# A change to a kernel

A Trainium2 kernel in raw Bass. Each change is traced through the code before it is run; then its result is given, and at the end why.

## The inputs

From the reference program:

~~~python
kernel_name = 'mk_lm_tower_d2_tok_ids256_r4_230e69'
~~~

The reference program's inputs, by name, type and shape:

~~~text
x: int32 [2, 1024]
L0_tok_W: float32 [50257, 64]
L0_attn_Wq: float32 [64, 64]
L0_attn_Wkv: float32 [128, 64]
L0_attn_Wproj: float32 [64, 64]
L0_attn_bproj: float32 [64]
L0_ffn_ln1_w: float32 [64]
L0_ffn_ln2_w: float32 [64]
L0_ffn_wq: float32 [64, 64]
L0_ffn_wk: float32 [32, 64]
L0_ffn_wv: float32 [32, 64]
L0_ffn_wo: float32 [64, 64]
L0_ffn_router_w: float32 [8, 64]
L0_ffn_w1: float32 [8, 170, 64]
L0_ffn_w2: float32 [8, 64, 170]
L0_ffn_w3: float32 [8, 170, 64]
L1_attn_u_w: float32 [192, 64]
L1_attn_u_b: float32 [192]
L1_attn_v_w: float32 [192, 64]
L1_attn_v_b: float32 [192]
L1_attn_o_w: float32 [64, 192]
L1_attn_o_b: float32 [64]
L1_attn_t_w: float32 [64, 64]
L1_attn_t_b: float32 [64]
L1_attn_pos_w: float32 [8, 1]
L1_attn_pos_b: float32 [8]
L1_attn_rpe_lw: float32 [3, 8, 8]
L1_attn_rpe_lb: float32 [3, 8]
L1_attn_out_w: float32 [192, 8]
L1_attn_out_b: float32 [192]
L1_ffn_weight: float32 [64, 64]
L1_ffn_bias: float32 [64]
~~~

## The kernel

This version passes the check below. Parts that the changes do not touch are left out, as marked.

~~~python
from contextlib import ExitStack
import numpy as np
import concourse.bass as bass
from concourse import mybir
F32 = mybir.dt.float32
F32R = mybir.dt.float32r
BF16 = mybir.dt.bfloat16
I32 = mybir.dt.int32
ALU = mybir.AluOpType
ACT = mybir.ActivationFunctionType
AXX = mybir.AxisListType.X
P = 128
B, N, C = 2, 1024, 64
NT = N // P
H1 = 8
NH, NKV, HD = 4, 2, 16
NE, HID = 8, 170
NPAIR = NE // 2
REM = HID - P
D1 = 192
R = 8
LAYERS = 3
# ... lines 23 to 29 stand in the diff
CONSTANTS = {n: i + 1 for i, n in enumerate(("geo_zero", "geo_ones", "va1_ones", "va2_zero", "va2_ones", "wst_zero",
                                             "wpc_zero", "k_ones"))}
# ... lines 32 to 38 stand in the diff
TERMS_K = [0, 1, 2, 0, 1, 0]
MROW = 16 * len(TERMS_Q)
KROWS = MROW + 3
TOPK_OFF = float(NE)
LAG = 4
GSLOTS = LAG + 1
ALL_PAIRS = 4 * NPAIR
# ... lines 46 to 50 left out
ROW_CHUNKS = [(hh, i, c) for hh in range(NH) for i in range(NT) for c in range(i // 4 + 1)]
# ... lines 52 to 64 left out
for _n, _w in (("q1", P), ("kv1", 2 * P), ("proj1", P), ("q2", P), ("q2r", P), ("k2", 64), ("k2r", 64), ("v2", 64),
               ("wo2", P), ("v3", 2 * D1), ("u3", 2 * D1), ("o3", 3 * P), ("t3", P), ("w4", P),
               ("bproj", P), ("ub", 2 * D1), ("vb", 2 * D1), ("ob", P), ("tb", P), ("b4", P), ("ln2", P),
# ... lines 68 to 73 left out
for _n, _w in (("lag", 2 * P), ("ones", P), ("l0", P), ("l1", P), ("l2", P), ("pw", 1), ("pb", 1), ("b0", 1), ("b1", 1),
               ("b2", 1), ("outw", NW * D1), ("alt", NM * 2)):
# ... lines 76 to 80 left out
for _n, _w in (("w1", 12 * P), ("w3", 12 * P), ("rt", 8), ("w2m", NE * 64), ("w2r", NPAIR * P), ("ii", 64)):
# ... lines 82 to 84 left out
NSPLIT = ECOLS["rt"][1]
def spread(v, dim, n):
    v = v.unsqueeze(dim)
    shape = list(v.shape)
    shape[dim] = n
    return v.broadcast_to(shape)
def build(nc, idx, emb, pe, wpack, rpack, epack, ident, bfc, rope, tm, tu, tk, scr_q, scr_k, out):
    with ExitStack() as ctx:
        def sb(name, shape, dt=F32):
            return ctx.enter_context(nc.sbuf_tensor(name, shape, dt))
        def sem(name):
            return ctx.enter_context(nc.semaphore(name))
        ps = ctx.enter_context(nc.psum_tensor("ps", [P, 8, 512], F32))
        idx_s = sb("idx_s", [P, NT * B], I32)
        w = sb("w", [P, WTOT])
# ... lines 100 to 106 stand in the diff
        h = sb("h", [P, NT, B, C])
        xc = sb("xc", [P, NT, B, C])
        sq = sb("sq", [P, NT, B, C])
        x1 = sb("x1", [P, NT, B, C])
        xT = sb("xT", [P, N])
        st = sb("st", [P, 12, NT * B])
        rw = sb("rw", [P, 8, NT * B * NE])
        def W(name, lo=0, hi=None):
            a, b = WCOLS[name]
            return w[:, a + lo:(b if hi is None else a + hi)]
        def RP(name):
            a, b = RCOLS[name]
            return rp[:, a:b]
        def E(name, lo=0, hi=None):
            a, b = ECOLS[name]
            return ew[:, a - NSPLIT + lo:(b if hi is None else a + hi) - NSPLIT]
        def EP(piece, name, lo, hi):
# ... lines 124 to 129 stand in the diff
        def plan(region, *parts):
            at, views = 0, []
            for shape, dt in parts:
                cols = int(np.prod(shape)) // (2 if dt == BF16 else 1)
                v = region[:, at:at + cols]
                at += cols
                v = v if dt == F32 else v.bitcast(dt)
                names = ["a", "b", "c", "d"][:len(shape)]
                if len(shape) > 1:
                    v = v.rearrange("p (%s) -> p %s" % (" ".join(names), " ".join(names)),
                                    **dict(zip(names[1:], shape[1:])))
                views.append(v)
            assert at <= region.shape[1], (at, region.shape)
            return views
        qst, kst, yT, pt = plan(arena, ([B * NH, N], BF16), ([B * NKV, N], BF16), ([B, N], F32), ([2, NH, N], F32))
        _, _, _, pieces_q, pieces_k, e_raw = plan(arena, ([B * NH, N], BF16), ([B * NKV, N], BF16), ([B, N], F32),
                                                  ([3, N], BF16), ([3, N], BF16), ([NSPLIT], F32))
        _, _, rope_s, tm_s = plan(arena, ([B * NH, N], BF16), ([B * NKV, N], BF16), ([2, N], F32), ([2, NM, L], F32))
        fhl, sil, gh, wb, zp_ = plan(arena, ([NT, B, P], F32), ([2, 512], F32), ([GSLOTS, 3, 512], F32),
# ... lines 149 to 151 left out
        us, vs, osp, prd = plan(arena, ([NT, 384], F32), ([NT, 384], F32), ([NB * NK, 2, 384], F32), ([4, 2, 384], F32))
        _, yT3 = plan(arena, ([NT, 384], F32), ([NT, 3, P], F32))
        gt2 = sb("gt2", [P, P])
        af = sb("af", [P, NK, 2, NW, D1])
        afx = sb("afx", [P, 2, NW, D1])
        cbd = sb("cbd", [P, 144])
        tmp = sb("tmp", [P, N])
        va2 = sb("va2", [P, NT, B, NKV, 32])
        mrow = sb("mrow", [32, 3, P], BF16)
        mtmp = sb("mtmp", [32, P])
# ... lines 162 to 167 stand in the diff
        share = sb("share", [P, 2 * NSPLIT + B * N])
        pe_s, va1, kf1, qf1, qr, kr_, gt, rh, geo = plan(
# ... lines 170 to 176 stand in the diff
        dve_chain, act_chain, pool_chain = sem("dve_chain"), sem("act_chain"), sem("pool_chain")
        names = {}
        def S(name):
            if name not in names:
                names[name] = sem(name)
            return names[name]
        def mm(o, l, r, start=True, stop=True, **kw):
            return nc.tensor.matmul(o, l, r, start=start, stop=stop, **kw)
        block = ctx.enter_context(nc.Block())
        @block.sync
        def _(sp):
# ... lines 188 to 191 left out
            sp.dma_start(w[:], wpack).then_inc(ld_w, 16)
            sp.dma_start(rope_s[:], rope).then_inc(ld_rope, 16)
            sp.dma_start(bfc_s[:], bfc).then_inc(ld_bf, 16)
            sp.wait_ge(gathered[0], 8 * NT * B)
            sp.wait_ge(gathered[1], 8 * NT * B)
# ... lines 197 to 214 left out
            for s in range(2):
                sp.dma_start(tu_s[:, s], tu[s]).then_inc(ld_u, 16)
# ... lines 217 to 229 left out
        def _(pool):
            def step(ins):
                chain[0] += 1
                ins.then_inc(pool_chain, 1)
                pool.wait_ge(pool_chain, chain[0])
            chain = [0]
            pool.wait_ge(ld_idx, 16)
            for j in range(NT):
                for b in range(B):
                    n = j * B + b
                    nc.gpsimd.indirect_dma_start(
                        xc[:, j, b, :], None, emb,
# ... lines 242 to 248 stand in the diff
            nc.gpsimd.memset(va2[:, :, :, :, HD:HD + 1], 1.0).then_inc(S("constants"), 1)
            nc.gpsimd.memset(wst[:], 0.0).then_inc(S("constants"), 1)
            pool.wait_ge(S("constants"), CONSTANTS["wst_zero"])
# ... lines 252 to 257 stand in the diff
                    n = t * NPAIR + pr
                    pool.wait_ge(S("zpair"), n + 1)
                    z = zacc[b][:, hf * 512:(hf + 1) * 512]
                    if pr == 0:
                        nc.gpsimd.tensor_copy(z, zp_[:, n % 2, :]).then_inc(S("zsum"), 1)
# ... lines 263 to 284 stand in the diff
                for j in range(NT):
                    if j % 4 == 0:
                        pe.wait_ge(ready, values[j // 4])
                    ins = nc.tensor.transpose(ps[:, banks + j // 4, (j % 4) * P:(j % 4 + 1) * P],
                                              src[:, j].rearrange("p b c -> p (b c)"), idt[:])
                    if j % 4 == 3:
                        ins.then_inc(done, 1)
            def projection(x, weights, banks, done):
                for j in range(NT):
                    if j % 4 == 0:
                        pe.wait_ge(S(x + ("_lo", "_hi")[j // 4]), 1)
                    ins = mm(ps[:, banks + j // 4, (j % 4) * P:(j % 4 + 1) * P], xT[:, j * P:(j + 1) * P], W(weights))
                    if j % 4 == 3:
                        ins.then_inc(done, 1)
            def keep_warm(n, bank):
                for _ in range(n):
                    mm(ps[:, bank], ident_b, bfc_s[:, 0:512])
            pe.wait_ge(ld_rp, 16)
            pe.wait_ge(ld_id, 16)
            for i in range(LAYERS + 1):
                pe.wait_ge(S("r_sq"), i + 1)
                mm(ps[:, 0, 0:2 * P], RP("ones"), rh[:, 1]).then_inc(S("r_ss"), 1)
                if i < LAYERS:
                    pe.wait_ge(S("r_act"), i + 1)
                    mm(ps[:, 1, 0:2 * P], RP("l%d" % i), rh[:, 3]).then_inc(S("r_lin"), 1)
# ... lines 310 to 313 left out
            pe.wait_ge(ld_w, 16)
            for c in range(2):
                pe.wait_ge(S(("xT1_lo", "xT1_hi")[c]), 1)
                mm(ps[:, 4 + c], W("q1"), xT[:, c * 512:(c + 1) * 512]).then_inc(S("q1"), 1)
            pe.wait_ge(S("r_act"), LAYERS + 1)
            nc.tensor.transpose(ps[:, 7, 0:P], rh[:, 3, 0:P], idt[:])
            nc.tensor.transpose(ps[:, 7, P:2 * P], rh[:, 3, P:2 * P], idt[:]).then_inc(S("r_T"), 1)
            KVB = (0, 1, 2, 3)
            for j in range(NT):
                mm(ps[:, KVB[j // 2], (j % 2) * 256:(j % 2 + 1) * 256], xT[:, j * P:(j + 1) * P], W("kv1")).then_inc(S("kv1"), 1)
            keep_warm(6, 6)
            pe.wait_ge(S("constants"), CONSTANTS["va1_ones"])
            for j in range(NT):
# ... lines 327 to 329 left out
                ins = mm(ps[:, 6, 0:P + 1], kf1[:, j].rearrange("p b c -> p (b c)"), va1[:, j, 0:P + 1],
# ... lines 331 to 334 left out
            for j in range(NT):
                ins = mm(ps[:, j // 2, (j % 2) * 256:(j % 2) * 256 + 144], qf1[:, j * P:(j + 1) * P], cbd[:])
# ... lines 337 to 342 left out
            pe.wait_ge(S("geo_done"), 2 * NW)
# ... lines 344 to 377 left out
            pe.wait_ge(S("constants"), CONSTANTS["k_ones"])
            pe.wait_ge(S("af_done"), 2 * NK + 2)
            pe.wait_ge(ld_bf, 16)
            def score_rows(b, n):
# ... lines 382 to 385 left out
                bank = row_bank(n)
# ... lines 387 to 393 left out
            def score_cols(b, step_n):
# ... lines 395 to 400 left out
                bank = 2 + 2 * (n % 2)
# ... lines 402 to 410 left out
            def weighted(b, j, c):
# ... lines 412 to 417 left out
                for hh in range(NH):
                    ins = mm(ps[32 * hh:32 * hh + 32, 6 + c, lo - c * 512:512], va2[:, j, b, hh // 2, :],
                             pt[:, j % 2, hh, lo:(c + 1) * 512], start=(j == 0), stop=(j == 4 * c + 3),
                             tile_position=(0, 32 * hh))
# ... lines 422 to 468 left out
            for half in range(2):
                pe.wait_ge(S("fhl"), 2 * half + 2)
                for b in range(B):
                    bank = (0, 4)[b] + half
# ... lines 473 to 502 left out
            def spread_weights(n):
# ... lines 504 to 509 left out
                mm(ps[:, 7], selw(b, pr), wst[:, hf * 512:(hf + 1) * 512]).then_inc(S("wbp"), 1)
            def down_main(n):
# ... lines 512 to 515 left out
                for k in range(2):
                    e = 2 * pr + k
                    mm(ps[64 * k:64 * k + 64, 5 + n % 2], E("w2m", e * 64, (e + 1) * 64), gh[:, n % GSLOTS, k, :], start=True,
                       stop=False, tile_position=(0, 64 * k), skip_group_check=True)
            def down_rest(n):
                pr = order[n][1]
                for k in range(2):
                    r = k ^ (n % 2)
                    ins = mm(ps[64 * k:64 * k + 64, 5 + n % 2], E("w2r", pr * P + 64 * k, pr * P + 64 * k + 64)[64 * r:64 * r + 64],
                             gh[64 * r:64 * r + 64, n % GSLOTS, 2, :], start=False, stop=True,
                             tile_position=(64 * r, 64 * k), skip_group_check=True)
# ... lines 527 to 535 left out
            def experts_out(t):
                b, hf = t // 2, t % 2
                pe.wait_ge(S("zsum"), NPAIR * (t + 1))
                if t == 0:
                    pe.wait_ge(S("silu"), 3 * ALL_PAIRS)
                for j in range(4 * hf, 4 * hf + 4):
                    ins = mm(ps[:, hf, (j % 4) * P + b * 64:(j % 4) * P + b * 64 + 64], zacc[b][:, j * P:(j + 1) * P], E("ii"))
                if b == 1:
                    ins.then_inc(S("moe"), 1)
            order = [(t, pr) for t in range(4) for pr in range(NPAIR)]
            for n, (t, pr) in enumerate(order):
# ... lines 547 to 553 left out
                if n == LAG - 1:
                    pe.wait_ge(S("wpc"), 3)
                    for j in range(NT):
                        ins = mm(ps[0:96, 6 + j // 4, (j % 4) * P:(j % 4 + 1) * P], wpc[:, j].rearrange("p q e -> p (q e)"), ident_b)
                    ins.then_inc(S("wT"), 1)
            experts_out(3)
# ... lines 560 to 598 stand in the diff
                    if n >= 2:
                        pe.wait_ge(S("yT3"), n - 1)
                    for c in range(3):
                        ins = nc.tensor.transpose(ps[:, 4 + n % 2, c * P:(c + 1) * P],
                                                  y3[:, n % 2, c * P:(c + 1) * P], idt[:])
# ... lines 604 to 609 stand in the diff
                        ins = mm(ps[:, 6 + blk, jj * P:(jj + 1) * P], yT3[:, n, c, :], W("o3", c * P, (c + 1) * P),
                                 start=(c == 0), stop=(c == 2))
                ins.then_inc(S("o3"), 1)
# ... lines 613 to 623 stand in the diff
                ins.then_inc(S("inv"), 1)
                if unit >= 1:
                    back_transposes(unit - 1)
            output_projection(0)
            back_transposes(NB * NU - 1)
# ... lines 629 to 636 left out
        def _(act):
            chain = [0]
            def step(ins):
                chain[0] += 1
                ins.then_inc(act_chain, 1)
                act.wait_ge(act_chain, chain[0])
            def evac(bank, done_wait, value, out_sem, scale=None):
                act.wait_ge(done_wait, value)
                if scale is None:
                    nc.scalar.copy(xT[:, 0:512], ps[:, bank]).then_inc(out_sem, 1)
                else:
                    nc.scalar.activation(xT[:, 0:512], ps[:, bank], ACT.Copy, scale=scale).then_inc(out_sem, 1)
# ... lines 649 to 659 left out
            nc.scalar.activation(rh[:, 0], RP("lag"), ACT.Identity, scale=RP("pw"), bias=RP("pb")).then_inc(S("r_h"), 1)
            for i in range(LAYERS):
# ... lines 662 to 664 left out
                nc.scalar.activation(rh[:, 2], ps[:, 0, 0:2 * P], ACT.Sqrt, scale=1.0 / R).then_inc(S("r_rms"), 1)
                act.wait_ge(S("r_lin"), i + 1)
                nc.scalar.activation(rh[:, 0], ps[:, 1, 0:2 * P], ACT.Identity, bias=RP("b%d" % i)).then_inc(S("r_h"), 1)
# ... lines 668 to 671 left out
            nc.scalar.activation(rh[:, 2], ps[:, 0, 0:2 * P], ACT.Sqrt, scale=1.0 / R).then_inc(S("r_rms"), 1)
# ... lines 673 to 691 left out
            def af_copy(n, bank):
                act.wait_ge(S("afp"), n + 1)
                dst = afx[:, 1] if n == 2 * NK else af[:, n // 2, n % 2]
                nc.scalar.copy(dst.rearrange("p d c -> p (d c)").rearrange("p (x c) -> p x c", x=2),
                               ps[:, bank:bank + 2, 0:288]).then_inc(S("af_done"), 1)
# ... lines 697 to 717 left out
            act.wait_ge(S("constants"), CONSTANTS["va2_ones"])
# ... lines 719 to 723 left out
            nc.scalar.copy(afx[:, 0], af[:, 0, 0]).then_inc(S("af_done"), 1)
            for b in range(B):
                for step_n, (j, heads) in enumerate(COL_STEPS):
# ... lines 727 to 730 left out
                    bank = 2 + 2 * (n % 2)
                    if len(heads) == 1:
                        dst = pt[:, j % 2, heads[0], j * P:N]
                        src = ps[:, bank:bank + 2].rearrange("p a t -> p (a t)")[:, j * P:N]
                    else:
                        dst = pt[:, j % 2, heads[0]:heads[1] + 1, j * P:N]
                        src = ps[:, bank:bank + 2, j * P - 512:512]
                    nc.scalar.activation(dst, src, ACT.Exp, scale=HD ** -0.5).then_inc(S("exp_done"), 1)
# ... lines 739 to 743 left out
            squares(2, x1)
# ... lines 745 to 752 left out
            next_function(ACT.Silu)
            for n in range(ALL_PAIRS):
                for n3 in range(3):
# ... lines 756 to 759 left out
                    nc.scalar.activation(sil[:, m % 2], ps[:, m % 2], ACT.Silu).then_inc(S("silu"), 1)
# ... lines 761 to 766 left out
                if n == LAG - 1:
                    act.wait_ge(S("wT"), 1)
                    act.wait_ge(S("constants"), CONSTANTS["wst_zero"])
# ... lines 770 to 774 left out
            next_function(ACT.Silu)
            act.wait_ge(S("T3"), 1)
            nc.scalar.copy(xT[:, 0:L // 2], ps[:, 2, 0:L // 2][:, ::-1]).then_inc(S("xT3_lo"), 1)
            nc.scalar.copy(xT[:, L // 2:L], ps[:, 2, L // 2:L]).then_inc(S("xT3_lo"), 1)
            def y_columns(n):
                act.wait_ge(S("yTp"), n + 1)
# ... lines 781 to 789 stand in the diff
                if unit >= 1:
                    act.wait_ge(S("inv_read"), unit)
                nc.scalar.copy(tmp[:, 0:384], ps[:, 2 * (unit % 2), 0:384]).then_inc(S("inv_even"), 1)
                for k in range(2):
                    if unit >= 1:
                        y_columns(2 * (unit - 1) + k)
            for n in range(2 * NB * NU - 2, 2 * NB * NU):
# ... lines 797 to 800 left out
            nc.scalar.activation(st[:, 3], st[:, 2], ACT.Sqrt, scale=1.0 / D1).then_inc(S("roots"), 1)
            next_function(ACT.Silu)
            for a in range(2):
                act.wait_ge(S("e3"), a + 1)
                v = xc[:, 4 * a:4 * a + 4]
                nc.scalar.activation(v, v, ACT.Silu).then_inc(S("xr"), 1)
# ... lines 807 to 812 left out
        def _(dve):
            V = nc.vector
            chain = [0]
            def step(ins):
                chain[0] += 1
                ins.then_inc(dve_chain, 1)
                dve.wait_ge(dve_chain, chain[0])
            def evac(bank, done_wait, value, out_sem, scale=None):
                dve.wait_ge(done_wait, value)
                if scale is None:
                    V.tensor_copy(xT[:, 512:N], ps[:, bank]).then_inc(out_sem, 1)
                else:
                    V.tensor_scalar(xT[:, 512:N], ps[:, bank], scale, None, ALU.mult).then_inc(out_sem, 1)
            def per_token(v):
                return spread(v, 2, C)
# ... lines 828 to 839 left out
            def square_sums(i):
                for a in range(2):
                    dve.wait_ge(S("squared"), 2 * i + a + 1)
                    step(V.tensor_reduce(hst(1, a), half3(sq, a), AXX, ALU.add))
            def centre(i, var_sem, complete=None):
                for a in range(2):
                    if complete:
                        complete(a)
                    step(V.tensor_reduce(hst(0, a), half3(h, a), AXX, ALU.add))
                    V.scalar_tensor_tensor(out=half3(xc, a), in0=spread(hst(0, a), 2, C), scalar=-1.0 / C, in1=half3(h, a),
                                           op0=ALU.mult, op1=ALU.add).then_inc(S("centred"), 1)
                square_sums(i)
                V.tensor_scalar(st[:, 2], st[:, 1], 1.0 / C, 1e-5, ALU.mult, ALU.add).then_inc(var_sem, 1)
            def scale_rows(dst, src, k, done):
                for a in range(2):
                    V.tensor_tensor(half3(dst, a), half3(src, a), spread(hst(k, a), 2, C), ALU.mult).then_inc(done, 1)
            def add_bank(t, banks, ready):
                def complete(a):
                    dve.wait_ge(ready, a + 1)
                    step(V.tensor_tensor(half2(t, a), half2(t, a), ps[:, banks + a], ALU.add))
                return complete
            def weigh(n):
# ... lines 862 to 865 left out
                V.tensor_tensor(zp_[:, n % 2], ps[:, 5 + n % 2], wb[:, n % 2], ALU.mult).then_inc(S("zpair"), 1)
            dve.wait_ge(ld_rp, 16)
            def square(i):
# ... lines 869 to 871 left out
                V.tensor_tensor(rh[:, 1], rh[:, 0], rh[:, 0], ALU.mult).then_inc(S("r_sq"), 1)
            def normalise(i):
                dve.wait_ge(S("r_rms"), i + 1)
                step(V.tensor_scalar(rh[:, 2], rh[:, 2], 1e-8, None, ALU.add))
                step(V.reciprocal(rh[:, 2], rh[:, 2]))
                V.scalar_tensor_tensor(out=rh[:, 3], in0=rh[:, 0], scalar=0.0, in1=rh[:, 2], op0=ALU.max,
                                       op1=ALU.mult).then_inc(S("r_act"), 1)
# ... lines 879 to 883 left out
            def embed(a):
                if a == 1:
                    normalise(LAYERS - 1)
                dve.wait_ge(gathered[a], 8 * NT * B)
                js = slice(4 * a, 4 * a + 4)
                step(V.tensor_tensor(h[:, js], xc[:, js], spread(pe_s[:, js], 2, B), ALU.add))
# ... lines 890 to 896 left out
            dve.wait_ge(S("xT1_lo"), 1)
            dve.wait_ge(S("xT1_hi"), 1)
            dve.wait_ge(S("q1"), 2)
            qps = ps[:, 4:6].rearrange("p a t -> p (a t)")
            V.tensor_scalar(tmp[:], qps, 0.0, None, ALU.min).then_inc(S("qmin"), 1)
# ... lines 902 to 907 stand in the diff
                V.tensor_tensor(geo[:, 0, :, d * GR:d * GR + R], plus, minus, ALU.add).then_inc(S("geo_done"), 1)
                V.tensor_tensor(geo[:, 1, :, d * GR:d * GR + R], plus, minus, ALU.subtract).then_inc(S("geo_done"), 1)
            kps = ps[:, 0:4].rearrange("p a (g k c) -> p (a g) k c", g=4, k=2)[:, :, 0, :]
            kf3 = kf1.rearrange("p j b c -> p (j b) c")
# ... lines 912 to 915 left out
            for a in range(2):
                g = slice(8 * a, 8 * a + 8)
                dve.wait_ge(S("kexp"), a + 1)
                V.scalar_tensor_tensor(out=kf3[:, g], in0=kps[:, g], scalar=0.0, in1=kf3[:, g], op0=ALU.max,
                                       op1=ALU.add).then_inc(S("kf1"), 1)
            dve.wait_ge(S("qexp"), 1)
            V.scalar_tensor_tensor(out=qf1[:], in0=qps, scalar=0.0, in1=qf1[:], op0=ALU.max, op1=ALU.add).then_inc(S("qf1"), 1)
            dve.wait_ge(S("ctx1"), 1)
            dve.wait_ge(ld_w, 16)
            V.tensor_tensor(cbd[:, 0:P], ps[:, 6, 0:P], W("mask_c"), ALU.mult).then_inc(S("cbd"), 1)
            V.tensor_scalar(cbd[:, P:144], W("mask_k"), ps[:, 6, P:P + 1], None, ALU.mult).then_inc(S("cbd"), 1)
            nd = ps[:, 0:4].rearrange("p a (g x) -> p (a g) x", g=2)
            den = rw[:, 0].rearrange("p (j g) -> p j g", g=16)
            for a in range(2):
# ... lines 930 to 933 left out
                V.tensor_tensor(sq[:, js].rearrange("p j b (g d) -> p j (b g) d", d=8),
                                nd[:, js, 0:P].rearrange("p j (g d) -> p j g d", d=8),
                                spread(den[:, js], 3, 8), ALU.mult).then_inc(S("attn1"), 1)
            step(V.tensor_tensor(h[:].rearrange("p j b c -> p j (b c)"), h[:].rearrange("p j b c -> p j (b c)"),
                                 spread(W("bproj"), 1, NT), ALU.add))
            evac(5, S("T1b"), 2, S("xT1b_hi"))
            centre(1, S("mean_squares"), add_bank(h, 0, S("o1")))
            dve.wait_ge(S("roots"), NORMS["std2"])
            step(V.reciprocal(st[:, 4], st[:, 3]))
# ... lines 943 to 948 stand in the diff
            scale_rows(sq, x1, 7, S("n2"))
            evac(3, S("T2"), 2, S("xT2_hi"), scale=W("ln1"))
            dve.wait_ge(ld_rope, 16)
            dve.wait_ge(S("qk2"), 1)
            step(V.tensor_tensor(qr[:], ps[:, 4:6].rearrange("p a t -> p (a t)"), rope_s[:, 0], ALU.mult))
            dve.wait_ge(S("qk2"), 2)
            V.tensor_tensor(tmp[:], ps[:, 6:8].rearrange("p a t -> p (a t)"), rope_s[:, 1], ALU.mult).then_inc(S("qrot"), 1)
            dve.wait_ge(S("qrot"), 1)
            V.tensor_tensor(qr[:], qr[:], tmp[:], ALU.add).then_inc(S("qrot"), 1)
            dve.wait_ge(S("qrot"), 2)
            dve.wait_ge(S("qk2"), 4)
            step(V.tensor_tensor(kr[:], ps[0:64, 0:2].rearrange("p a t -> p (a t)"), rope_s[0:64, 0], ALU.mult))
            V.tensor_tensor(tmp[0:64], ps[0:64, 2:4].rearrange("p a t -> p (a t)"), rope_s[0:64, 1], ALU.mult).then_inc(S("krot"), 1)
            dve.wait_ge(S("krot"), 1)
            V.tensor_tensor(kr[:], kr[:], tmp[0:64], ALU.add).then_inc(S("qrot"), 1)
            dve.wait_ge(S("qrot"), 3)
            for n, (x, pcs, t) in enumerate(((qr[:], pieces_q, tmp[:]), (kr[:], pieces_k[0:64], qf1[0:64]))):
                dve.wait_ge(S("rounded"), n + 1)
                V.tensor_tensor(t, x, pcs[:, 0], ALU.subtract).then_inc(S("rest"), 1)
            for n, (pcs, t) in enumerate(((pieces_q, tmp[:]), (pieces_k[0:64], qf1[0:64]))):
                dve.wait_ge(S("rounded"), n + 3)
                V.tensor_tensor(pcs[:, 2], t, pcs[:, 1], ALU.subtract).then_inc(S("k_pieces"), 1)
            dve.wait_ge(S("k_pieces"), 2)
            dve.wait_ge(ld_e, 32)
            dve.wait_ge(S("af_done"), 2 * NK + 2)
            V.tensor_copy(e_hi[:], e_raw).then_inc(S("e_split"), 1)
            dve.wait_ge(S("e_split"), 1)
            V.tensor_tensor(e_lo[:], e_raw, e_hi[:].bitcast(F32), ALU.subtract).then_inc(S("e_split"), 1)
            def maxima(b):
                mx = rw[:, b, 0:32]
                m2 = rw[:, 2 + b, 0:32]
                for n, (hh, i, c) in enumerate(ROW_CHUNKS):
# ... lines 981 to 983 left out
                    dst = (mx if c == 0 else m2)[:, hh * NT + i:hh * NT + i + 1]
                    V.tensor_reduce(dst, ps[:, row_bank(n), 0:wd], AXX, ALU.max).then_inc(S("max_read"), 1)
                at = (b + 1) * len(ROW_CHUNKS)
                dve.wait_ge(S("max_read"), at)
# ... lines 988 to 990 left out
                V.tensor_scalar(mx, mx, -1.0, None, ALU.mult).then_inc(S("max_all"), 1)
# ... lines 992 to 994 left out
                bank = 6 if b == 0 else 0
                step(V.tensor_copy(mrow[:, 0], ps[0:32, bank, 0:P]))
                step(V.tensor_tensor(mtmp[:], ps[0:32, bank, 0:P], mrow[:, 0], ALU.subtract))
                step(V.tensor_copy(mrow[:, 1], mtmp[:]))
                V.tensor_tensor(mrow[:, 2], mtmp[:], mrow[:, 1], ALU.subtract).then_inc(S("max_pieces"), 1)
            maxima(0)
            maxima(1)
            def divide(b, js):
# ... lines 1003 to 1006 left out
                V.tensor_tensor(sq[:, js, b, :].rearrange("p j (h d) -> p j h d", d=HD), y[:, :, :, 0:HD],
                                spread(dn, 3, HD), ALU.mult).then_inc(S("yn"), 1)
# ... lines 1009 to 1019 left out
            for a in range(2):
                dve.wait_ge(S("o2"), a + 1)
                V.tensor_tensor(half2(x1, a), half2(x1, a), ps[:, 2 + a], ALU.add).then_inc(S("centred"), 1)
            square_sums(2)
            V.tensor_scalar(st[:, 2], st[:, 1], 1.0 / C, 1e-6, ALU.mult, ALU.add).then_inc(S("mean_squares"), 1)
            dve.wait_ge(S("roots"), NORMS["rms2b"])
            step(V.reciprocal(st[:, 4], st[:, 3]))
            for a in range(2):
# ... lines 1028 to 1032 left out
                V.tensor_tensor(lo, half3(xc, a), hi, ALU.subtract).then_inc(S("fhl"), 1)
# ... lines 1034 to 1043 left out
            V.tensor_tensor(g3(0), lg, each(st[:, 5]), ALU.subtract).then_inc(S("lmax"), 1)
            gates = [0]
            def gate():
# ... lines 1047 to 1052 left out
                V.tensor_tensor(gh[:, n % GSLOTS, n3], ps[:, 2 + m % 3], sil[:, m % 2], ALU.mult).then_inc(S("gated"), 1)
            eidx, enum = (W(k).rearrange("p (g e) -> p g e", e=NE) for k in ("eidx", "enum"))
            dve.wait_ge(S("lexp"), 1)
            step(V.tensor_reduce(st[:, 6], g3(1), AXX, ALU.add))
            step(V.reciprocal(st[:, 6], st[:, 6]))
            step(V.tensor_tensor(g3(2), g3(1), each(st[:, 6]), ALU.mult))
            for k in range(2):
# ... lines 1060 to 1063 left out
                step(V.scalar_tensor_tensor(out=g3(4), in0=g3(4), scalar=-TOPK_OFF, in1=eidx, op0=ALU.mult, op1=ALU.add))
# ... lines 1065 to 1067 left out
                if k == 0:
                    step(V.scalar_tensor_tensor(out=g3(3), in0=g3(5), scalar=-2.0, in1=g3(2), op0=ALU.mult, op1=ALU.add))
                    gate()
            step(V.tensor_tensor(st[:, 7], st[:, 7], st[:, 8], ALU.add))
            step(V.tensor_scalar(st[:, 7], st[:, 7], 1e-9, None, ALU.add))
            gate()
            step(V.reciprocal(st[:, 7], st[:, 7]))
            step(V.tensor_tensor(g3(5), g3(5), g3(6), ALU.add))
            gate()
            step(V.tensor_tensor(g3(5), g3(5), g3(2), ALU.mult))
            step(V.tensor_tensor(g3(7), g3(5), each(st[:, 7]), ALU.mult))
            gate()
            dve.wait_ge(S("constants"), CONSTANTS["wpc_zero"])
# ... lines 1081 to 1084 left out
            step(V.tensor_tensor(r16, w16, pieces_w[0], ALU.subtract))
# ... lines 1086 to 1088 left out
            V.tensor_tensor(pieces_w[2], r16, pieces_w[1], ALU.subtract).then_inc(S("wpc"), 1)
# ... lines 1090 to 1096 left out
            centre(3, S("mean_squares"), add_bank(h, 0, S("moe")))
            dve.wait_ge(S("roots"), NORMS["std3"])
            step(V.reciprocal(st[:, 4], st[:, 3]))
            scale_rows(x1, xc, 4, S("n3"))
# ... lines 1101 to 1142 stand in the diff
            dve.wait_ge(S("uv_silu"), 2 * NT)
            for unit in range(NB * NU):
                dve.wait_ge(S("inv_even"), unit + 1)
                odd = ps[:, 1 + 2 * (unit % 2), 0:384]
                if unit >= 1:
                    dve.wait_ge(S("yTp"), 2 * unit)
                step(V.tensor_tensor(y3[:, 0], tmp[:, 0:384], odd, ALU.add))
                V.tensor_tensor(y3[:, 1], tmp[:, 0:384], odd, ALU.subtract).then_inc(S("inv_read"), 1)
                dve.wait_ge(S("inv_read"), unit + 1)
                at = 4 * (unit // NU) + unit % NU
                V.tensor_tensor(y3[:, 0], y3[:, 0], us[:, at], ALU.mult).then_inc(S("y3"), 1)
                V.tensor_tensor(y3[:, 1], y3[:, 1], us[:, at + NU], ALU.mult).then_inc(S("y3"), 1)
            for a in range(2):
                dve.wait_ge(S("o3"), a + 1)
                V.tensor_tensor(half2(xc, a), half2(xc, a), ps[:, 6 + a], ALU.subtract).then_inc(S("d3"), 1)
            evac(5, S("T3b"), 2, S("xT3b_hi"))
            for a in range(2):
                dve.wait_ge(S("t3"), a + 1)
                V.tensor_tensor(halfj(xc, a), ps[:, a].rearrange("p (j x) -> p j x", j=4), spread(W("tb"), 1, 4),
                                ALU.add).then_inc(S("centred"), 1)
# ... lines 1163 to 1165 left out
            step(V.tensor_scalar(st[:, 3], st[:, 3], 1e-8, None, ALU.add))
            step(V.reciprocal(st[:, 4], st[:, 3]))
            scale_rows(xc, xc, 4, S("e3"))
            def add_branch(a):
                dve.wait_ge(S("xr"), a + 1)
                step(V.tensor_tensor(half2(h, a), half2(h, a), half2(xc, a), ALU.add))
# ... lines 1172 to 1177 left out
            step(V.tensor_tensor(hj, hj, spread(W("b4"), 1, NT), ALU.add))
            for a in range(2):
                dve.wait_ge(S("o4"), a + 1)
                V.tensor_tensor(half2(sq, a), half2(h, a), ps[:, 4 + a], ALU.add).then_inc(S("final"), 1)
# ... lines 1182 to 1211 left out
def kernel(**inputs):
# ... lines 1213 to 1259 left out
    rp = np.zeros((P, RTOT), f32)
# ... lines 1261 to 1263 left out
    groups = P // R
    side = np.arange(L, dtype=f32).reshape(NM, P)
    lag = np.zeros((2 * groups, P), f32)
    lag[:NW * 2 * NM] = np.concatenate([mid + sign * side for mid in (0, L, -L) for sign in (1, -1)])
    rput("lag", np.repeat(lag, R, 0).reshape(2, P, P).transpose(1, 0, 2).reshape(P, 2 * P))
    g = np.arange(P) // R
    rput("ones", (g[:, None] == g[None, :]).astype(f32))
    for i in range(LAYERS):
        bd = np.zeros((P, P), f32)
        for q in range(groups):
            bd[q * R:(q + 1) * R, q * R:(q + 1) * R] = a["L1_attn_rpe_lw"][i].T
# ... lines 1275 to 1278 left out
    ow = np.zeros((NM, 32, NW, D1), f32)
    for d in range(NW):
        ow[:, d * GR:d * GR + R, d] = a["L1_attn_out_w"].T
        ow[:, d * GR + R, d] = a["L1_attn_out_b"]
    rput("outw", ow.reshape(P, NW * D1))
    rput("alt", alt)
    ep = np.zeros((P, ETOT), f32)
    for name, key in (("w1", "L0_ffn_w1"), ("w3", "L0_ffn_w3")):
        src = a[key]
        t = np.zeros((12, P, C), f32)
        for pr in range(NPAIR):
# ... lines 1290 to 1298 left out
    t = np.zeros((P, NPAIR, 2, C), f32)
    for pr in range(NPAIR):
        for k in range(2):
            t[64 * (k ^ pr % 2):64 * (k ^ pr % 2) + REM, pr, k] = w2[2 * pr + k, :, P:].T
# ... lines 1303 to 1309 stand in the diff
    for b in range(B):
        for pr in range(NPAIR):
            for k in range(2):
                for pc in range(3):
                    c0 = 3 * P + (b * NPAIR + pr) * P + 64 * k
                    bfc[32 * pc + b * NE + 2 * pr + k, c0:c0 + 64] = 1.0
    bfc = bfc.astype(ml_dtypes.bfloat16)
    idx = np.ascontiguousarray(a["x"].reshape(B, NT, P).transpose(2, 1, 0).reshape(P, NT * B))
    arrays = {"idx": idx, "emb": np.ascontiguousarray(a["L0_tok_W"]), "pe": positions(), "wpack": wp, "rpack": rp,
              "epack": ep, "ident": np.eye(P, dtype=f32), "bfc": bfc, "rope": rope_tables(), "tm": tm, "tu": tu, "tk": tk}
# ... lines 1320 to 1328 left out
~~~

## The check

Each version is built for the chip and then run in the instruction-level simulator with its race detector on. The run must end, and the outputs must be finite and agree with the reference within bounds. A version can fail by a data race, a semaphore race, a deadlock, NaN or inf, wrong values, a read of memory that it has not written, or a refusal by the build. The simulator fills memory that was never written with NaN and refuses most reads of bytes that still belong to an earlier tile.

## Change 1, to the kernel above

~~~diff
--- before.py
+++ after.py
@@ -23,7 +23,9 @@
 L = N // 2
 NB = N // L
 NW = 3
-WINDOW = {(0, 0): 0, (0, 1): 1, (1, 0): 2, (1, 1): 0}
+STREAMS = 3
+V_TILES = (0, 2, 1, 3, 4, 6, 5, 7)
+STREAM_WINDOW = (1, 2, 0)
 NU = L // 2 // P
 NM = L // P
 NK = L // P
@@ -32,7 +34,6 @@
 NORMS = {"var1": 1, "var2": 2, "msq2": 3, "var2b": 4, "var3": 5, "var3b": 6, "var4": 7,
          "std1": 1, "std2": 2, "rms2": 3, "rms2b": 4, "std3": 5, "rms3b": 6, "std4": 7}
 EARLY_AF = 7
-PRODUCTS = 2 * NB
 GR = R + 1
 NEG = -1.0e30
 TERMS_Q = [0, 0, 0, 1, 1, 2]
@@ -100,7 +101,7 @@
         rp = sb("rp", [P, RTOT])
         ew = sb("ew", [P, ETOT - NSPLIT])
         idt = sb("idt", [P, P])
-        bfc_s = sb("bfc_s", [P, 3 * P + B * NPAIR * P], BF16)
+        bfc_s = sb("bfc_s", [P, 4 * P + B * NPAIR * P], BF16)
         arena = sb("arena", [P, 2 * NT * N])
         tu_s = sb("tu_s", [P, 2, NU, L])
         tk_s = sb("tk_s", [P, 2, NK, L // 2])
@@ -124,6 +125,7 @@
             a = ECOLS[name][0]
             return piece[:, a + lo:a + hi]
         mask_ts, mask_st, ident_b = bfc_s[:, 0:P], bfc_s[:, P:2 * P], bfc_s[:, 2 * P:3 * P]
+        one_rows = bfc_s[0:96, 3 * P + B * NPAIR * P:4 * P + B * NPAIR * P]
         def selw(b, pr):
             a = 3 * P + (b * NPAIR + pr) * P
             return bfc_s[:, a:a + P]
@@ -162,6 +164,7 @@
         wpc = sb("wpc", [P, NT, 3, 32], BF16)
         unused = sb("unused", [1, 16])
         wst = sb("wst", [P, N], BF16)
+        uvb = sb("uvb", [96, 2, D1], BF16)
         with ExitStack() as experts:
             e_hi, e_lo, xs = (experts.enter_context(nc.sbuf_tensor(n, sh, F32R)) for n, sh in (
                 ("e_hi", [P, NSPLIT]), ("e_lo", [P, NSPLIT]), ("xs", [P, B, N])))
@@ -170,7 +173,7 @@
             share, ([NT, C], F32), ([NT, 132], F32), ([NT, B, C], F32), ([N], F32), ([N], F32), ([N], F32),
             ([2, L], F32), ([4, 2 * P], F32), ([2, NM, 32], F32))
         kr = kr_[0:64]
-        veo, y3, ssum = plan(share, ([2, NB, NU, 384], F32), ([2, 384], F32), ([2 * NB, 2, 384], F32))
+        veo, vsum, y3, ssum = plan(share, ([2, NB, NU, 384], F32), ([2, NU, 384], F32), ([2, 384], F32), ([2, 2, 384], F32))
         ld_idx, ld_pe, ld_rp, ld_id, ld_w, ld_bf, ld_rope, ld_m, ld_e, ld_u, ld_k = (
             sem(n) for n in ("ld_idx", "ld_pe", "ld_rp", "ld_id", "ld_w", "ld_bf", "ld_rope", "ld_m", "ld_e", "ld_u", "ld_k"))
         gathered = [sem("gathered_lo"), sem("gathered_hi")]
@@ -242,7 +245,7 @@
                         bass.IndirectOffsetOnAxis(ap=idx_s[:, n:n + 1], axis=0)).then_inc(gathered[j // 4], 16)
             nc.gpsimd.memset(geo[:], 0.0).then_inc(S("constants"), 1)
             pool.wait_ge(S("constants"), CONSTANTS["geo_zero"])
-            nc.gpsimd.memset(geo[:, 0, :, 0:NW * GR].rearrange("p q (d n) -> p q d n", n=GR)[:, :, :, R], 2.0).then_inc(S("constants"), 1)
+            nc.gpsimd.memset(geo[:, 0, :, R:R + 1], 2.0).then_inc(S("constants"), 1)
             nc.gpsimd.memset(va1[:, :, P:P + 1], 1.0).then_inc(S("constants"), 1)
             nc.gpsimd.memset(va2[:], 0.0).then_inc(S("constants"), 1)
             pool.wait_ge(S("constants"), CONSTANTS["va2_zero"])
@@ -252,6 +255,16 @@
             nc.gpsimd.memset(wpc[:], 0.0).then_inc(S("constants"), 1)
             pool.wait_ge(S("constants"), CONSTANTS["wpc_zero"])
             nc.gpsimd.memset(kst[MROW:KROWS], 1.0).then_inc(S("constants"), 1)
+            pool.wait_ge(ld_w, 16)
+            pool.wait_ge(S("constants"), CONSTANTS["k_ones"])
+            bias = W("ub", 0, 4 * D1).rearrange("p (x b c) -> p x b c", x=2, b=B)[0:96, :, 0]
+            left = x1[0:96].rearrange("p j b c -> p (j b c)")[:, 0:2 * D1].rearrange("p (x c) -> p x c", x=2)
+            step(nc.gpsimd.tensor_copy(uvb[:], bias))
+            step(nc.gpsimd.tensor_tensor(left, bias, uvb[:], ALU.subtract))
+            step(nc.gpsimd.tensor_copy(uvb[32:64], left[32:64]))
+            step(nc.gpsimd.tensor_copy(uvb[64:96], left[64:96]))
+            step(nc.gpsimd.tensor_tensor(left[64:96], left[64:96], uvb[64:96], ALU.subtract))
+            nc.gpsimd.tensor_copy(uvb[64:96], left[64:96]).then_inc(S("bias_pieces"), 1)
             for t in range(4):
                 b, hf = t // 2, t % 2
                 for pr in range(NPAIR):
@@ -263,22 +276,22 @@
                     else:
                         pool.wait_ge(S("zsum"), n)
                         nc.gpsimd.tensor_tensor(z, z, zp_[:, n % 2, :], ALU.add).then_inc(S("zsum"), 1)
-            pool.wait_ge(S("uv_silu"), NT)
-            nc.gpsimd.tensor_tensor(veo[:, 1, 1], vs[:, 4:6], vs[:, 6:8], ALU.subtract).then_inc(S("folded_pool"), 1)
-            for n in range(NB * NK):
-                kt, i = n // NB, n % NB
-                for o in range(NB):
-                    q = NB * n + o
-                    pool.wait_ge(S("prd"), 2 * (q + 1))
-                    if i == 0:
-                        dst = osp[:, o * NK + kt]
-                    else:
-                        dst = ssum[:, (kt % 2) * NB + o]
-                        if kt >= 2:
-                            pool.wait_ge(S("spectra"), NB * (kt - 2) + o + 1)
-                    p1, p2 = prd[:, 2 * (q % 2)], prd[:, 2 * (q % 2) + 1]
-                    nc.gpsimd.tensor_tensor(dst[:, 0], p1[:, 0], p1[:, 1], ALU.subtract).then_inc(S("part"), 1)
-                    nc.gpsimd.tensor_tensor(dst[:, 1], p2[:, 0], p2[:, 1], ALU.add).then_inc(S("part"), 1)
+            for n in range(STREAMS * NK):
+                kt, x = n // STREAMS, n % STREAMS
+                pool.wait_ge(S("prd"), 2 * (n + 1))
+                if x < 2:
+                    dst = osp[:, (1 - x) * NK + kt]
+                else:
+                    dst = ssum[:, kt % 2]
+                    if kt >= 2:
+                        pool.wait_ge(S("spectra0"), kt - 1)
+                        pool.wait_ge(S("spectra1"), kt - 1)
+                p1, p2 = prd[:, 2 * (n % 2)], prd[:, 2 * (n % 2) + 1]
+                nc.gpsimd.tensor_tensor(dst[:, 0], p1[:, 0], p1[:, 1], ALU.subtract).then_inc(S("part"), 1)
+                nc.gpsimd.tensor_tensor(dst[:, 1], p2[:, 0], p2[:, 1], ALU.add).then_inc(S("part"), 1)
+                if x == 2:
+                    pool.wait_ge(S("part"), 2 * (n + 1))
+                    nc.gpsimd.tensor_tensor(osp[:, NK + kt], osp[:, NK + kt], dst, ALU.add).then_inc(S("spectra1"), 1)
         @block.tensor
         def _(pe):
             def transposes(src, banks, ready, done, values=(1, 2)):
@@ -560,39 +573,43 @@
             keep_warm(22, 6)
             transposes(x1, 2, S("n3"), S("T3"))
             def uv(n):
-                tile = n % NT
+                tile = V_TILES[n] if n < NT else n - NT
                 at = (tile // 4) * L + (1 - tile // 2 % 2) * (L // 2) + tile % 2 * P
-                bank = 4 + n % 4 if n < NT else tile
-                mm(ps[:, bank, 0:384], xT[:, at:at + P], W(("v3", "u3")[n // NT])).then_inc(S("uv"), 1)
-            for n in range(2 * NT):
-                if 4 <= n < NT:
-                    pe.wait_ge(S("uv_read"), n - 3)
-                if n % 4 == 0 and n < NT:
+                bank = 4 + 2 * (n % 2) if n < NT else 6
+                for b in range(B):
+                    mm(ps[:, bank + b, 0:D1], xT[64 * b:64 * b + 64, at:at + P],
+                       W(("v3", "u3")[n // NT], b * D1, (b + 1) * D1)[64 * b:64 * b + 64],
+                       start=True, stop=False, tile_position=(64 * b, 0), skip_group_check=True)
+                mm(ps[:, bank:bank + 2, 0:D1], one_rows, spread(uvb[:, 1 - n // NT], 1, B), start=False, stop=True,
+                   skip_group_check=True).then_inc(S("uv"), 1)
+            pe.wait_ge(S("bias_pieces"), 1)
+            for n in range(NT):
+                if n >= 2:
+                    pe.wait_ge(S("uv_silu"), n - 1)
+                if n % 4 == 0:
                     pe.wait_ge(S(("xT3_lo", "xT3_hi")[n // 4]), 2)
-                if n >= NT + 4:
-                    pe.wait_ge(S("uv_read"), n - 7)
                 uv(n)
+            pe.wait_ge(S("uv_silu"), NT)
+            uv(NT)
             pe.wait_ge(ld_u, 32)
-            for n in range(NB * NK):
-                kt, i = n // NB, n % NB
-                if n < 4:
-                    pe.wait_ge(S("uv_read"), NT + 2 * n + 2)
-                if n == 0:
-                    pe.wait_ge(S("folded"), 2)
-                if n == 1:
-                    pe.wait_ge(S("folded"), 3)
-                    pe.wait_ge(S("folded_pool"), 1)
-                if n >= 4:
-                    pe.wait_ge(S("prd"), PRODUCTS * (n - 3))
+            for n in range(STREAMS * NK):
+                kt, x = n // STREAMS, n % STREAMS
+                if n < 3:
+                    pe.wait_ge(S("folded"), (4, 8, 10)[n])
+                if n >= 3:
+                    pe.wait_ge(S("prd"), 2 * (n - 2))
                 for s in range(2):
                     for u in range(NU):
-                        ins = mm(ps[:, 2 * (n % 4) + s, 0:384], tu_s[:, s, u, kt * P:(kt + 1) * P], veo[:, s, i, u, :],
-                                 start=(u == 0), stop=(u == NU - 1))
+                        ins = mm(ps[:, 2 * (n % 3) + s, 0:384], tu_s[:, s, u, kt * P:(kt + 1) * P],
+                                 vsum[:, s, u] if x == 2 else veo[:, s, x, u], start=(u == 0), stop=(u == NU - 1))
                 ins.then_inc(S("spec"), 1)
+                if 1 <= n < NT:
+                    pe.wait_ge(S("uv_silu"), NT + n)
+                    uv(NT + n)
             pe.wait_ge(ld_k, 32)
             def back_transposes(unit):
                 if unit == 0:
-                    pe.wait_ge(S("prd"), PRODUCTS * (NB * NK))
+                    pe.wait_ge(S("prd"), 2 * STREAMS * NK)
                 for k in range(2):
                     n = 2 * unit + k
                     pe.wait_ge(S("y3"), n + 1)
@@ -604,6 +621,7 @@
                     ins.then_inc(S("yTp"), 1)
             def output_projection(blk):
                 pe.wait_ge(S("yT3"), 2 * NU * (blk + 1))
+                pe.wait_ge(S("uv_silu"), 2 * NT)
                 for jj in range(4):
                     n = 2 * (2 * blk + jj - 2) if jj >= 2 else 2 * (2 * blk + 1 - jj) + 1
                     for c in range(3):
@@ -613,11 +631,11 @@
             for unit in range(NB * NU):
                 blk, u = unit // NU, unit % NU
                 if unit < 2:
-                    pe.wait_ge(S("prd"), PRODUCTS * (5 + unit))
+                    pe.wait_ge(S("prd"), 2 * (STREAMS * NK - 2 + unit))
                 else:
                     pe.wait_ge(S("inv_read"), unit - 1)
                 for kt in range(NK):
-                    pe.wait_ge(S("spectra"), NB * kt + blk + 1)
+                    pe.wait_ge(S("spectra%d" % blk), kt + 1)
                     for s in range(2):
                         ins = mm(ps[:, 2 * (unit % 2) + s, 0:384], tk_s[:, s, kt, u * P:(u + 1) * P],
                                  osp[:, blk * NK + kt, s], start=(kt == 0), stop=(kt == NK - 1))
@@ -781,9 +799,11 @@
                 src = ps[:, 4 + n % 2, 0:384].rearrange("p (c t) -> p c t", c=3)
                 nc.scalar.copy(yT3[:, n], src[:, :, ::-1] if n % 2 else src).then_inc(S("yT3"), 1)
             for n in range(2 * NT):
-                act.wait_ge(S("uv_read"), n + 1)
-                dst = (vs if n < NT else us)[:, n % NT]
-                nc.scalar.activation(dst, dst, ACT.Silu).then_inc(S("uv_silu"), 1)
+                act.wait_ge(S("uv"), n + 1)
+                bank = 4 + 2 * (n % 2) if n < NT else 6
+                dst = vs[:, V_TILES[n]] if n < NT else us[:, n - NT]
+                nc.scalar.activation(dst.rearrange("p (b c) -> p b c", b=B), ps[:, bank:bank + 2, 0:D1],
+                                     ACT.Silu).then_inc(S("uv_silu"), 1)
             next_function(ACT.Sqrt)
             for unit in range(NB * NU):
                 act.wait_ge(S("inv"), unit + 1)
@@ -902,6 +922,8 @@
             dve.wait_ge(S("r_T"), 1)
             dve.wait_ge(S("constants"), CONSTANTS["geo_ones"])
             step(V.tensor_copy(rh[:, 1], ps[:, 7, 0:2 * P]))
+            others = rh[:, 1, 64:NW * 64].rearrange("p (d x) -> p d x", d=NW - 1)
+            step(V.tensor_tensor(others, others, spread(rh[:, 1, 0:64], 1, NW - 1), ALU.subtract))
             for d in range(NW):
                 plus, minus = (rh[:, 1, (2 * d + sd) * 32:(2 * d + sd + 1) * 32].rearrange("p (q r) -> p q r", r=R)
                                for sd in range(2))
@@ -943,6 +965,7 @@
             step(V.tensor_tensor(st[:, 5], st[:, 4], st[:, 4], ALU.mult))
             step(V.tensor_tensor(st[:, 5], st[:, 5], st[:, 1], ALU.mult))
             V.tensor_scalar(st[:, 5], st[:, 5], 1.0 / C, 1e-6, ALU.mult, ALU.add).then_inc(S("mean_squares"), 1)
+            dve.wait_ge(S("bias_pieces"), 1)
             step(V.tensor_tensor(flat3(x1), flat3(xc), per_token(st[:, 4]), ALU.mult))
             dve.wait_ge(S("roots"), NORMS["rms2"])
             step(V.reciprocal(st[:, 7], st[:, 6]))
@@ -1101,42 +1124,33 @@
             dve.wait_ge(S("T3"), 2)
             V.tensor_copy(xT[:, L:L + L // 2], ps[:, 3, 0:L // 2][:, ::-1]).then_inc(S("xT3_hi"), 1)
             V.tensor_copy(xT[:, L + L // 2:N], ps[:, 3, L // 2:L]).then_inc(S("xT3_hi"), 1)
-            def uv_bias(n):
-                dve.wait_ge(S("uv"), n + 1)
-                bank = 4 + n % 4 if n < NT else n % NT
-                dst = (vs if n < NT else us)[:, n % NT]
-                V.tensor_tensor(dst, ps[:, bank, 0:384], W("vb" if n < NT else "ub"), ALU.add).then_inc(S("uv_read"), 1)
-            for n in range(NT + 4):
-                uv_bias(n)
-            dve.wait_ge(S("uv_silu"), NT)
-            V.tensor_tensor(veo[:, 0, 0], vs[:, 0:2], vs[:, 2:4], ALU.add).then_inc(S("folded"), 1)
-            V.tensor_tensor(veo[:, 1, 0], vs[:, 0:2], vs[:, 2:4], ALU.subtract).then_inc(S("folded"), 1)
-            V.tensor_tensor(veo[:, 0, 1], vs[:, 4:6], vs[:, 6:8], ALU.add).then_inc(S("folded"), 1)
-            for n in range(NT + 4, 2 * NT):
-                uv_bias(n)
-            def spectra(kt, o):
-                q = NB * (NB * kt + 1) + o
-                dve.wait_ge(S("part"), 2 * (q + 1))
-                V.tensor_tensor(osp[:, o * NK + kt], osp[:, o * NK + kt], ssum[:, (kt % 2) * NB + o],
-                                ALU.add).then_inc(S("spectra"), 1)
+            for i in range(NB):
+                for u in range(NU):
+                    dve.wait_ge(S("uv_silu"), 4 * i + 2 * u + 2)
+                    a, b = vs[:, 4 * i + u], vs[:, 4 * i + NU + u]
+                    V.tensor_tensor(veo[:, 0, i, u], a, b, ALU.add).then_inc(S("folded"), 1)
+                    V.tensor_tensor(veo[:, 1, i, u], a, b, ALU.subtract).then_inc(S("folded"), 1)
+            dve.wait_ge(S("folded"), 4 * NB)
+            for s in range(2):
+                V.tensor_tensor(vsum[:, s], veo[:, s, 0], veo[:, s, 1], ALU.add).then_inc(S("folded"), 1)
+            def spectra(kt):
+                dve.wait_ge(S("part"), 2 * STREAMS * (kt + 1))
+                V.tensor_tensor(osp[:, kt], osp[:, kt], ssum[:, kt % 2], ALU.add).then_inc(S("spectra0"), 1)
             dve.wait_ge(S("af_done"), 2 * NK + 2)
-            for n in range(NB * NK):
-                kt, i = n // NB, n % NB
+            for n in range(STREAMS * NK):
+                kt, x = n // STREAMS, n % STREAMS
+                d = STREAM_WINDOW[x]
                 dve.wait_ge(S("spec"), n + 1)
-                pcs = ps[:, 2 * (n % 4):2 * (n % 4) + 2, 0:384].rearrange("p s (b c) -> p s b c", b=B)
-                for o in range(NB):
-                    q, d = NB * n + o, WINDOW[i, o]
-                    if q >= 2:
-                        dve.wait_ge(S("part"), 2 * (q - 1))
-                    own, cross = (prd[:, 2 * (q % 2) + x].rearrange("p s (b c) -> p s b c", b=B) for x in range(2))
-                    sc = (afx[:] if kt == 0 else af[:, kt])[:, :, d]
-                    V.tensor_tensor(own, pcs, spread(af[:, kt, ::-1, d], 2, B), ALU.mult).then_inc(S("prd"), 1)
-                    V.tensor_tensor(cross, pcs, spread(sc, 2, B), ALU.mult).then_inc(S("prd"), 1)
-                if i == 0 and kt >= 1:
-                    for o in range(NB):
-                        spectra(kt - 1, o)
-            for o in range(NB):
-                spectra(NK - 1, o)
+                pcs = ps[:, 2 * (n % 3):2 * (n % 3) + 2, 0:384].rearrange("p s (b c) -> p s b c", b=B)
+                if n >= 2:
+                    dve.wait_ge(S("part"), 2 * (n - 1))
+                own, cross = (prd[:, 2 * (n % 2) + y].rearrange("p s (b c) -> p s b c", b=B) for y in range(2))
+                sc = (afx[:] if kt == 0 else af[:, kt])[:, :, d]
+                V.tensor_tensor(own, pcs, spread(af[:, kt, ::-1, d], 2, B), ALU.mult).then_inc(S("prd"), 1)
+                V.tensor_tensor(cross, pcs, spread(sc, 2, B), ALU.mult).then_inc(S("prd"), 1)
+                if x == 0 and kt >= 1:
+                    spectra(kt - 1)
+            spectra(NK - 1)
             step(V.tensor_tensor(flat2(h), flat2(h), flat2(x1), ALU.add))
             step(V.tensor_tensor(xc[:].rearrange("p j b c -> p j (b c)"), x1[:].rearrange("p j b c -> p j (b c)"),
                                  spread(W("ob"), 1, NT), ALU.subtract))
@@ -1303,7 +1317,8 @@
     ep[:, ECOLS["w2r"][0]:ECOLS["w2r"][1]] = t.reshape(P, -1)
     ep[:, ECOLS["ii"][0]:ECOLS["ii"][1]] = np.concatenate([np.eye(C, dtype=f32)] * 2)
     pq = np.arange(P)
-    bfc = np.zeros((P, 3 * P + B * NPAIR * P), f32)
+    bfc = np.zeros((P, 4 * P + B * NPAIR * P), f32)
+    bfc[0:96:32, 3 * P + B * NPAIR * P:] = 1.0
     bfc[:, 0:P] = np.where(pq[None, :] <= pq[:, None], 0.0, NEG)
     bfc[:, P:2 * P] = np.where(pq[None, :] >= pq[:, None], 0.0, NEG)
     bfc[:, 2 * P:3 * P] = np.eye(P)
~~~

### Trace

1. The hunks, in order.
- Constants: `WINDOW` and `PRODUCTS` go; `STREAMS = 3`, `V_TILES` and `STREAM_WINDOW = (1, 2, 0)` come in.
- `bfc_s` grows by P bf16 columns, with view `one_rows` on partitions 0-95; new `uvb [96, 2, D1]` in bf16.
- `share`: adds `vsum`, moves `y3`, shrinks `ssum`.
- Pool: `geo` ones for d=0 only; builds `uvb` with `x1` as scratch, semaphore `bias_pieces`; new spectra loop with `part`, `spectra0`, `spectra1`.
- PE: `uv` splits into two 64-row matmuls plus a bias matmul on banks 4-7; new stream loop on banks 0-5, new waits on `uv_silu`, `prd`, `folded`.
- ACT: Silu straight from PSUM into `vs`/`us`.
- DVE: window subtraction in `rh`; wait before `x1`; fold, products and spectra rewritten.
- Host: `bfc` gets rows of ones at 0, 32 and 64.

2. Algebra. The removed `WINDOW` gives out0 = V0·w0 + V1·w2 and out1 = V0·w1 + V1·w0. The new streams are V0 with window 1, V1 with window 2, and V0+V1 with window 0. `dst = osp[:, (1 - x) * NK + kt]` sends x=0 to output 1 and x=1 to output 0; x=2 is added to both. This needs windows 1 and 2 to hold w1-w0 and w2-w0. `others = rh[:, 1, 64:NW * 64]` covers d=1,2, and `rh[:, 1, 0:64]` is d=0, by the slice `(2 * d + sd) * 32`. The later sum and difference are linear. The bias row must vanish in the differences, and `geo[:, 0, :, R:R + 1]` sets it for d=0 only. The in-place subtract lies between two completed `step` calls. The values agree.

3. Bias pieces. `ub` and `vb` are adjacent entries of width 2·D1, so `W("ub", 0, 4 * D1)` viewed `(x b c)` gives x=0 for ub and x=1 for vb. `uvb[:, 1 - n // NT]` selects vb for n<8. Rows 0-31 hold the rounded bias, rows 32-63 the rounded rest, rows 64-95 the second rest. Ones at rows 0, 32 and 64 add exactly these three. Each Pool instruction passes through `step`, which answers the Trainium skill's warning that consecutive Pool instructions do not order the Q7 cores. The final copy carries `bias_pieces`, awaited by PE before `uv` and by DVE before writing `x1`. All operands are in SBUF, so GpSimd may touch them. `w` is covered by `pool.wait_ge(ld_w, 16)`. Any earlier use of `x1` in omitted lines cannot be seen.

4. V tiles. NT=8, L=512, NU=2, NK=4. Tiles go 0,2,1,3,4,6,5,7 on banks 4/5 and 6/7 in turn. At n=2, `uv_silu >= 1` says bank 4/5 was read; at n=7, `uv_silu >= 6` covers n=5. ACT writes `vs[:, V_TILES[n]]`. DVE waits `4*i + 2*u + 2`: 2 covers tiles 0 and 2, 4 covers 1 and 3, 6 covers 4 and 6, 8 covers 5 and 7. These are exactly `vs[4i+u]` and `vs[4i+2+u]`. `folded` reaches 8 and then 10, and PE asks 4, 8, 10. That part closes.

5. U tiles. `uv(8)` writes banks 6/7 after `uv_silu >= 8`. Then n=1..7 issue uv(9..15), each after `uv_silu >= 8 + n`, so the preceding tile was read. Does PE wait for ACT while ACT waits for PE? For n=1, PE wants 9, produced from uv(8), already issued. For n=7 it wants 15, from uv(14), issued at n=6. No cycle.

6. Streams. There are 12, with banks `2 * (n % 3)`. At n=3 the wait is prd 2, at n=11 prd 18, which is the two products of n-3 each time. First uses: banks 0/1 were drained before `n3`; banks 2/3 by the xT3 copies; banks 4/5 by Silu 7. Inverse unit 0 takes banks 0/1 after prd 20, covering n=9; unit 1 takes banks 2/3 after prd 22, covering n=10. `back_transposes` waits prd 24 for banks 4/5. `output_projection` uses banks 6/7 after `uv_silu >= 16`. No bank is reused early.

7. Pool against DVE. Product slot n%2 is rewritten after part 2(n-1), which covers n-2. `ssum[kt % 2]` at kt=2 waits `spectra0 >= 1` and `spectra1 >= 1`. DVE raises the first at n=3, well before. At n=3, `spectra(0)` waits part 6, needing prd 6, already issued. `spectra(3)` waits part 24. Pool's own add waits `part >= 2*(n+1)`. PE then waits `spectra0` or `spectra1` at kt+1. The counts agree.

8. Space. `share` uses 3072+1536+768+1536 = 6912 fp32 columns. NSPLIT is 3072+8 = 3080, so there are 8208. `bfc_s` and `uvb` grow by 256 + 768 bytes per partition; the total cannot be formed from the printed lines.

9. The operands of `uv`. The two first matmuls write `ps[:, bank + b, 0:D1]` from row tiles 0 and 64, each to its own bank, so the row-tile collision does not arise. The third is one instruction with output `ps[:, bank:bank + 2, 0:D1]`. `ps` is `[P, 8, 512]` in fp32, so at n=0 its innermost runs are columns 0-191 of bank 4 and columns 0-191 of bank 5, 2048 bytes apart. The count is 384, below 512, and the moving operand `[96, 2, 192]` matches. Is it legal for one matmul to write two banks? The Trainium skill's PSUM page says a single matmul instruction on trn2 can target only one bank, each bank being a separate SRAM. No other printed matmul does this: `mm(ps[:, 4 + c], ...)` and the stream matmuls stay in one. Multi-bank views elsewhere are ACT or DVE operands. `skip_group_check=True` relates by its name to accumulation groups, and nothing printed makes a two-bank output legal.

10. If the operand were let through, would the values be right? Both banks have been started by their own `start=True` matmul on columns 0-191, so the unstarted bias matmul adds on set bits. Element-wise treatment gives the right sum. The only open matter is the instruction's legality, at build.

11. Weighing. Ordering, bank reuse, semaphore counts and algebra close. The one breach of a stated hardware rule is the bias matmul whose output spans banks 4 and 5 (or 6 and 7), met while the kernel is built, on every schedule. Whether the build enforces it on a strided output of 384 elements is not shown, which leaves a large chance of a pass. The forecast is a refusal at the build on that operand.

Verdict before the run: the build refuses it (chance of passing: 45 in 100).

### Result

The version failed with a data race.

~~~text
RaceCondition: Serialization hazard (Pool instruction with Q7 core 2 reading SBUF partitions 32-47 then Pool instruction with Q7 core 0 reading SBUF partitions 32-47): the earlier instruction completes at semaphore $111 >= 128 and engine Pool has only waited for $111 >= 0 when the current instruction issues; two Q7 cores both reading, or both writing, the same 16 SBUF partitions at the same time can corrupt data and hang the Pool engine (seen on trn2 hardware). Make the Pool engine wait for the earlier instruction's completion before it issues the current one.
Earlier instruction:
I-141 :  PL DMACopy out=[dt.float32@xc_set+448:[[1024, 128], [1, 64]]] in=[dt.float32@emb_set:[[64, 50257], [1, 64]], dt.int32@idx_s_set+7:[[16, 128], [1, 1]], R[Pool_last_index_139]] queue=qPoolDynamic mode=Copy oob_is_err=True cce_op=AluOpType.bypass single_packet=False ant_dge_precooked=False  update:S[gathered_lo]+=16
Current instruction:
I-184 :  PL TensorCopy wait:S[pool_chain]>=2 out=[dt.bfloat16@uvb_set+12288:[[384, 32], [1, 384]]] in=[dt.float32@x1_set+32768:[[1024, 32], [1, 384]]]  update:S[pool_chain]++1
~~~

## Trying a fix

The message pairs the gather with index column `idx_s_set+7` and `tensor_copy(uvb[32:64], left[32:64])`. Q7 cores are counted from the operand's start partition. The gather spans 128 partitions, so core 2 reads 32-47; the copy starts at 32, so core 0 reads them. Each `step` waits only on `pool_chain`. The gather completes on `gathered_lo`, where 8 gathers times 16 give 128, and Pool has waited for 0. The change's first Pool copy with a shifted start sets this off. Pool itself must wait for both `gathered` semaphores at `8 * NT * B`; the `gathered_hi` gathers and the copies at 64 have the same hazard. The last copy at 64 is outside `step`, and the next Pool compute instruction starts at 0, so its `bias_pieces` needs a direct Pool wait too.

~~~diff
--- before.py
+++ after.py
@@ -262,8 +262,11 @@
             step(nc.gpsimd.tensor_copy(uvb[:], bias))
             step(nc.gpsimd.tensor_tensor(left, bias, uvb[:], ALU.subtract))
+            pool.wait_ge(gathered[0], 8 * NT * B)
+            pool.wait_ge(gathered[1], 8 * NT * B)
             step(nc.gpsimd.tensor_copy(uvb[32:64], left[32:64]))
             step(nc.gpsimd.tensor_copy(uvb[64:96], left[64:96]))
             step(nc.gpsimd.tensor_tensor(left[64:96], left[64:96], uvb[64:96], ALU.subtract))
             nc.gpsimd.tensor_copy(uvb[64:96], left[64:96]).then_inc(S("bias_pieces"), 1)
+            pool.wait_ge(S("bias_pieces"), 1)
             for t in range(4):
                 b, hf = t // 2, t % 2
~~~

All sixteen gathers are complete before a Pool copy starts at partition 32, and the last copy at 64 is complete before the core mapping returns to start 0. The waits ask for full counts of work already issued, so they add no cycle and no space. The two-bank bias matmul and any left-out earlier use of `x1` remain untested risks. The run got past the build to the race check, which lowers the first risk, so a pass is more likely than not. Chance of passing: 72 in 100.

The patched version stopped with an error in the simulator.

~~~text

~~~

### A second try, on top of the first

The first try's hazard is no longer the reported failure; the run now stops with an error in the simulator whose text is empty, so the cause here is drawn from the code. The likely one is the operand that trace step 9 singled out. In `uv`, the bias matmul writes `ps[:, bank:bank + 2, 0:D1]`, 192 columns in each of two banks. One bank holds 512 fp32 values, so the second run starts 2048 bytes on, in another bank. The Trainium skill's PSUM page lets one matmul target a single bank, and all other printed matmuls do so. PE reaches this one only after `bias_pieces`, which the first race kept Pool from signalling. The repair needs one bias matmul per bank, both before the `uv` increment, which must stay one per `n`.

~~~diff
--- before.py
+++ after.py
@@ -584,6 +584,8 @@
                        W(("v3", "u3")[n // NT], b * D1, (b + 1) * D1)[64 * b:64 * b + 64],
                        start=True, stop=False, tile_position=(64 * b, 0), skip_group_check=True)
-                mm(ps[:, bank:bank + 2, 0:D1], one_rows, spread(uvb[:, 1 - n // NT], 1, B), start=False, stop=True,
-                   skip_group_check=True).then_inc(S("uv"), 1)
+                for b in range(B):
+                    ins = mm(ps[:, bank + b, 0:D1], one_rows, uvb[:, 1 - n // NT], start=False, stop=True,
+                             skip_group_check=True)
+                ins.then_inc(S("uv"), 1)
             pe.wait_ge(S("bias_pieces"), 1)
             for n in range(NT):
~~~

Each bias matmul now adds 192 columns onto one bank started by its own batch's matmul, with the same stationary rows and the same bias pieces. Matmuls complete in order, so the increment on the last covers both banks, and `uv` still rises once per tile. No space is added. The blank message leaves the diagnosis unproved: the error may lie in a left-out line or in another new operand, so the chance is only moderate. Chance of passing: 58 in 100.

The patched version passed the check.

The pass bears out both cures, though not on a chip: the gather waits remove the race, and one bias matmul per bank ends the blank error. That hunk also drops `spread`, so the run does not separate the two. "needs a direct Pool wait too" is too strong: DVE passes `bias_pieces` before any `zpair`, and Pool waits on `zpair`.

## Why change 1 failed

Two Q7 cores must not both read, or both write, the same 16 partitions at the same time, so Pool must not issue the later instruction before the earlier one is known to be complete. That rule is the message's; the Trainium skill's GPSIMD page adds that consecutive Pool instructions are no barrier between cores.

Before the change no wait on `gathered` by Pool was needed in the printed lines. The Pool reads there, by the gathers and by the later sums on `zp_`, `vs` and `prd`, all start at partition 0, and `kst[MROW:KROWS]`, which starts at partition 96, is only written, by a `memset`. The first two new steps start at partition 0, so each core keeps its own partitions.

The message reports this kind of hazard as seen on trn2; whether this pair would do harm on a chip stays open (not run).

The second fault falls under the PSUM page's rule that one matmul on trn2 targets a single bank. The blank error names no operand, but it ended once the bias matmul was split.

The trace in hindsight. Step 3 went wrong. It said "Each Pool instruction passes through `step`, which answers the Trainium skill's warning". `step` orders the new instructions among themselves, but does not show the gathers complete; the step did not ask whether Pool waits on `gathered`. The printed loop over `xc[:, j, b, :], None, emb` and the slices `uvb[32:64]` and `left[32:64]`, which shift the core map, would have shown it. The word "Each" is also untrue of the last copy, which carries `bias_pieces`. Step 11's claim that ordering closes, with the bias matmul as the one breach, falls with step 3.

Steps 9 to 11 picked out the right operand, `ps[:, bank:bank + 2, 0:D1]`, but the wrong place. The check builds before it simulates, and the run reached a race report, so the build did not refuse it. With the race gone the simulator stopped with a blank error, and the patched version, with one bias matmul per bank, passed. What a chip does with the two-bank output stays open (not run). The recounts in steps 4 to 8 hold.

To carry over. When a change adds a Pool compute instruction whose operand starts at another partition than those of the Pool instructions around it, find the pairs in which two different cores both read, or both write, the same 16 partitions, indirect gathers included. In each pair Pool needs a wait, directly or through another engine's semaphore, or an explicit drain, so that the earlier instruction is complete; a chain semaphore among the new instructions does not cover an older indirect gather, which completes at its own semaphore.
